# A change to a kernel

A Trainium2 kernel in raw Bass. Each change is traced through the code before it is run; then its result is given, and at the end why.

## The inputs

From the reference program:

~~~python
kernel_name = 'mk_adaln_d2_jaxref_r8_474e20'
~~~

The reference program's inputs, by name, type and shape:

~~~text
L0_attn_hidden_states: float32 [8, 256, 256]
L0_attn_W_DKV_w: float32 [64, 256]
L0_attn_W_DKV_b: float32 [64]
L0_attn_W_UK_w: float32 [2048, 64]
L0_attn_W_UK_b: float32 [2048]
L0_attn_W_UV_w: float32 [2048, 64]
L0_attn_W_UV_b: float32 [2048]
L0_attn_W_KR_w: float32 [64, 128]
L0_attn_W_KR_b: float32 [64]
L0_attn_W_DQ_w: float32 [192, 256]
L0_attn_W_DQ_b: float32 [192]
L0_attn_W_UQ_w: float32 [2048, 192]
L0_attn_W_UQ_b: float32 [2048]
L0_attn_W_QR_w: float32 [64, 128]
L0_attn_W_QR_b: float32 [64]
L0_attn_W_O_w: float32 [256, 2048]
L0_attn_W_O_b: float32 [256]
L0_ffn_router_w: float32 [8, 256]
L0_ffn_gate_w: float32 [8, 688, 256]
L0_ffn_up_w: float32 [8, 688, 256]
L0_ffn_down_w: float32 [8, 256, 688]
L0_c: float32 [8, 256]
L0_wmod: float32 [256, 1536]
L1_attn_Wc: float32 [256, 64]
L1_attn_bc: float32 [64]
L1_attn_Wcq: float32 [64, 256]
L1_attn_bcq: float32 [256]
L1_attn_Wqr: float32 [64, 128]
L1_attn_bqr: float32 [128]
L1_attn_Wckv: float32 [256, 64]
L1_attn_bckv: float32 [64]
L1_attn_Wck: float32 [64, 256]
L1_attn_bck: float32 [256]
L1_attn_Wkr: float32 [256, 128]
L1_attn_bkr: float32 [128]
L1_attn_Wv: float32 [64, 256]
L1_attn_bv: float32 [256]
L1_attn_Wo: float32 [256, 256]
L1_attn_bo: float32 [256]
L1_ffn_gate_w: float32 [256, 8]
L1_ffn_w_gate_up: float32 [8, 256, 1024]
L1_ffn_w_down: float32 [8, 512, 256]
L1_ffn_shared_gate_up: float32 [256, 1024]
L1_ffn_shared_down: float32 [512, 256]
L1_c: float32 [8, 256]
L1_wmod: float32 [256, 1536]
~~~

## The kernel

This version passes the check below. Parts that the changes do not touch are left out, as marked.

~~~python
from contextlib import ExitStack
import numpy as np
import concourse.bass as bass
from concourse import mybir
F32 = mybir.dt.float32
U32 = mybir.dt.uint32
ALU = mybir.AluOpType
ACT = mybir.ActivationFunctionType
AX = mybir.AxisListType.X
P = 128
NBATCH, SEQ, HID = 8, 256, 256
TOK = NBATCH * SEQ
TILES = TOK // P
TPB = SEQ // P
HC = HID // P
NH = 16
QC, KVC, D0 = 192, 64, 128
# ... lines 18 to 24 stand in the diff
F0C = 6
F1C = 4
NSPARSE = (2 * TOK + NE * (P - 1)) // P
EPS = 1e-5
SA, CA, GA, SB, CB, GB = range(6)
CT_SA, CT_CA = 0, 2
class Sems:
    def __init__(self, nc, ctx):
        self.nc, self.all = nc, []
        ctx.callback(self.free)
    def free(self):
        self.nc.clear_and_free_semaphores(self.all)
        self.nc.all_engine_barrier()
    def __call__(self, name):
        self.all.append(self.nc.alloc_semaphore(name))
        return self.all[-1]
class Steps:
    def __init__(self, eng, sem):
        self.eng, self.sem, self.base, self.n = eng, sem, 0, 0
    def start(self, base):
        self.base, self.n = base, 0
    def done(self, ins):
        self.n += 1
        ins.then_inc(self.sem, 1)
        self.eng.wait_ge(self.sem, self.base + self.n)
ROW_STEPS = 6
def row_scales(dve, own, sb, var_ready, root_done):
    var, rstd, t = sb["var"][:], sb["rstd"][:], sb["root"][:]
    for k in range(TILES):
        ins = dve.bn_stats(sb["stats"][:, k, :], sb["x"][:, k, :])
    own.done(ins)
    for k in range(TILES):
        ins = dve.bn_aggr(sb["mv"][:, k, :], sb["stats"][:, k, :])
    own.done(ins)
    dve.tensor_scalar(var, sb["mv"][:, :, 1], EPS, None, ALU.add).then_inc(var_ready, 1)
    dve.wait_ge(root_done, 1)
    own.done(dve.reciprocal(rstd, t))
    own.done(dve.tensor_tensor(t, rstd, rstd, ALU.mult))
    own.done(dve.tensor_tensor(t, t, var, ALU.mult))
    own.done(dve.tensor_scalar(t, t, -0.5, 1.5, ALU.mult, ALU.add))
    dve.tensor_tensor(rstd, rstd, t, ALU.mult).then_inc(root_done, 1)
    dve.wait_ge(root_done, 2)
def row_roots(act, sb, var_ready, root_done):
    act.wait_ge(var_ready, 1)
    act.activation(sb["root"][:], sb["var"][:], ACT.Sqrt).then_inc(root_done, 1)
def row(buf, k):
    return buf[:, bass.ds(k, 1), :].rearrange("p o c -> p (o c)")
def normalise(dve, sb, tile, xn):
    return dve.tensor_scalar(xn, sb["x"][:, bass.ds(tile, 1), :].rearrange("p o c -> p (o c)"),
                             sb["mv"][:, bass.ds(tile, 1), 0], sb["rstd"][:, bass.ds(tile, 1)], ALU.subtract, ALU.mult)
def setup(nc, io, sb, modd, xs_dram):
    with ExitStack() as ctx:
        cT = ctx.enter_context(nc.sbuf_tensor("cT", [P, 2, HC, NBATCH], F32))
        wmod = ctx.enter_context(nc.sbuf_tensor("wmod", [P, 2, HC, 6 * HID], F32))
        mod = ctx.enter_context(nc.sbuf_tensor("mod", [NBATCH, 2, 6 * HID], F32))
        zero = ctx.enter_context(nc.sbuf_tensor("zero", [P, 4 * HID], F32))
        ps = ctx.enter_context(nc.psum_tensor("mod_ps", [P, 8, 512], F32))
        sem = Sems(nc, ctx)
        loaded, ident_loaded, zeroed, cleared = sem("su_loaded"), sem("su_ident"), sem("su_zeroed"), sem("su_cleared")
        silu_done, mod_ps_done, mod_rows, mod_cols_ps, mod_cols, stored, own_s = (
# ... lines 85 to 87 left out
        def _(sp):
            sp.dma_start(cT[:], io["cT"]).then_inc(loaded, 16)
            sp.dma_start(wmod[:], io["wmod"]).then_inc(loaded, 16)
            sp.dma_start(sb["ident"][:], io["ident"]).then_inc(ident_loaded, 16)
            sp.dma_start(sb["x"][:], io["x"].rearrange("(t p) c -> p t c", p=P)).then_inc(ident_loaded, 16)
# ... lines 93 to 107 left out
        def _(act):
            act.wait_ge(loaded, 32)
            act.activation(cT[:], cT[:], ACT.Silu).then_inc(silu_done, 1)
        @block.tensor
        def _(pe):
            pe.wait_ge(silu_done, 1)
            for l in range(2):
                for n in range(3):
                    for c in range(HC):
                        last = pe.matmul(ps[0:NBATCH, 3 * l + n, :], cT[:, l, c, :], wmod[:, l, c, n * 512:(n + 1) * 512],
                                         start=(c == 0), stop=(c == HC - 1))
            last.then_inc(mod_ps_done, 1)
            pe.wait_ge(ident_loaded, 32)
            pe.wait_ge(mod_rows, 1)
            for l in range(2):
                for j in range(4):
                    src = mod[:, l, j * P:(j + 1) * P]
                    last = pe.transpose(ps[:, 6, (l * 4 + j) * NBATCH:(l * 4 + j + 1) * NBATCH], src, sb["ident"][0:NBATCH, 0:NBATCH])
            last.then_inc(mod_cols_ps, 1)
        @block.vector
        def _(dve):
# ... lines 129 to 148 left out
            dve.tensor_copy(sb["modT"][:].rearrange("p l j b -> p (l j b)"), ps[:, 6, 0:2 * 4 * NBATCH]).then_inc(mod_cols, 1)
            dve.wait_ge(mod_cols, 1)
STEPS = 8
def attention0(nc, io, sb, modd):
    with ExitStack() as ctx:
# ... lines 154 to 156 left out
        wlat = s("wlat", [P, HC, QC + 2 * KVC])
        blat = s("blat", [P, 3])
# ... lines 159 to 161 left out
        bo = s("bo", [P, HID])
        ps = ctx.enter_context(nc.psum_tensor("l0_ps", [P, 8, 512], F32))
        ident = sb["ident"]
        var_ready, root_done, own_s, zeroed, ga_loaded, xn_ready, unit_ps, unit_sb = (
            q("var_ready"), q("root_done"), q("own"), q("zeroed"), q("ga_loaded"), q("xn_ready"), q("unit_ps"), q("unit_sb"))
        scores, max_ready, exp_done, prob_ready, pT_ps, pT_act, pT_dve, ctx_ps, ctx_sb, out_ps, out_read = (
            q("scores"), q("max_ready"), q("exp_done"), q("prob_ready"), q("pT_ps"), q("pT_act"), q("pT_dve"), q("ctx_ps"), q("ctx_sb"),
            q("out_ps"), q("out_read"))
        with ExitStack() as pre:
# ... lines 171 to 173 left out
            wuq, wuk, wuv, woT = t("wuq", [P, NH, QC]), t("wuk", [P, NH, KVC]), t("wuv", [P, NH, KVC]), t("woT", [P, NH, HID])
            bup, bo_row, ones = t("bup", [P, 2, NH]), t("bo_row", [1, 2, HID]), t("ones", [1, P])
            loaded, onesd, fold_ps, fold_sb, bias_row, bias_ps = r("pw_loaded"), r("pw_ones"), r("fold_ps"), r("fold_sb"), r("bias_row"), r("bias_ps")
            block = pre.enter_context(nc.Block())
            @block.sync
            def _(sp):
                for dst, name in ((wuq, "l0_wuq"), (wuk, "l0_wuk"), (wuv, "l0_wuv"), (woT, "l0_woT"), (bup, "l0_bup"),
                                  (wlat, "l0_wlat"), (blat, "l0_blat")):
                    sp.dma_start(dst[:], io[name]).then_inc(loaded, 16)
                sp.dma_start(bo_row[:, 0, :], io["l0_bo"]).then_inc(loaded, 16)
            @block.tensor
            def _(pe):
                pe.wait_ge(loaded, 16 * 8)
                for h in range(NH):
# ... lines 188 to 194 left out
                for h in range(NH):
                    r0, c0 = (h % 2) * KVC, (h // 2 % 2) * HID
                    pe.matmul(ps[r0:r0 + KVC, h // 4, c0:c0 + HID], wuv[:, h, :], woT[:, h, :], start=True, stop=True)
                for h in range(NH):
                    ins = pe.matmul(ps[0:1, 5, 0:HID], bup[:, 1, h:h + 1], woT[:, h, :], start=(h == 0), stop=(h == NH - 1))
                ins.then_inc(fold_ps, 1)
                pe.wait_ge(bias_row, 1)
                pe.matmul(ps[:, 6, 0:HID], ones[:], bo_row[:, 1, :], start=True, stop=True).then_inc(bias_ps, 1)
            @block.vector
            def _(dve):
                dve.memset(ones[:], 1.0).then_inc(onesd, 1)
                dve.wait_ge(fold_ps, 1)
                dve.tensor_copy(aq[:, 0, :].rearrange("p (b c) -> p b c", b=2), ps[:, 0:2, :])
                dve.tensor_copy(aqb[:], ps[:, 4, 0:NH // 2])
# ... lines 209 to 211 left out
                dve.wait_ge(onesd, 1)
                dve.wait_ge(loaded, 16 * 8)
                dve.tensor_tensor(bo_row[:, 1, :], ps[0:1, 5, 0:HID], bo_row[:, 0, :], ALU.add).then_inc(bias_row, 1)
                dve.wait_ge(bias_ps, 1)
                dve.tensor_copy(bo[:], ps[:, 6, 0:HID])
        hT = s("hT", [P, HC, SEQ])
        xn = s("xn", [P, TPB, HID])
# ... lines 219 to 221 left out
        qT = s("qT", [P, 2, NH // 2, SEQ])
# ... lines 223 to 225 left out
        ctxT = s("ctxT", [P, 2, NH // 2 * P])
        ga = s("ga", [P, NBATCH, HID])
        y = s("y", [P, HID])
        S = lambda st: ps[:, 2 * (st % 2):2 * (st % 2) + 2, :]
        C, O, U = ps[:, 6, 0:2 * P], ps[:, 6, 2 * P:2 * P + HID], ps[:, 7, :]
        block = ctx.enter_context(nc.Block())
        ACT_UNITS, DVE_UNITS = (0, 1, 5, 6, 7), (2, 3, 4)
        def batches(eng, batch):
            batch(0, 0, True, False)
            with eng.Fori(0, NBATCH // 2 - 1) as k:
                batch(2 * k + 1, 1, False, False)
                batch(2 * k + 2, 0, False, False)
            batch(NBATCH - 1, 1, False, True)
        @block.sync
        def _(sp):
            sp.dma_start(ga[:], modd[0:1, :, GA * HID:(GA + 1) * HID].to_broadcast([P, NBATCH, HID])).then_inc(ga_loaded, 16)
            sp.wait_ge(ga_loaded, 16)
        @block.tensor
        def _(pe):
            def unit(i, u, b):
                if not (isinstance(i, int) and STEPS * i + u == 0):
                    pe.wait_ge(unit_sb, STEPS * i + u)
                if u == 0:
                    pe.wait_ge(xn_ready, i + 1)
                    for t in range(TPB):
                        for c in range(HC):
                            ins = pe.transpose(U[:, c * SEQ + t * P:c * SEQ + (t + 1) * P], xn[:, t, c * P:(c + 1) * P], ident[:])
                elif u == 1:
                    for c in range(HC):
                        pe.matmul(U[:, 0:SEQ], wlat[:, c, 0:P], hT[:, c, :], start=(c == 0), stop=(c == HC - 1))
                    for c in range(HC):
                        ins = pe.matmul(U[0:QC - P, SEQ:2 * SEQ], wlat[:, c, P:QC], hT[:, c, :], start=(c == 0), stop=(c == HC - 1))
                elif u == 2:
                    for c in range(HC):
                        ins = pe.matmul(U[:, 0:SEQ], wlat[:, c, QC:QC + P], hT[:, c, :], start=(c == 0), stop=(c == HC - 1))
                elif u == 3:
                    for t in range(TPB):
                        ins = pe.transpose(U[:, t * KVC:(t + 1) * KVC], ckv[0:KVC, b, 0, t * P:(t + 1) * P], ident[0:KVC, 0:KVC])
# ... lines 264 to 270 left out
            def score(st, b):
# ... lines 272 to 274 left out
                ins.then_inc(scores, 1)
            def out(n, half):
                pe.wait_ge(ctx_sb, n + 1)
                for p in range(NH // 2):
                    ins = pe.matmul(O, ctxT[:, half, p * P:(p + 1) * P], wvo[:, p, :], start=(p == 0), stop=(p == NH // 2 - 1))
                ins.then_inc(out_ps, 1)
            def batch(i, b, first, last):
                for st in range(STEPS):
                    n = STEPS * i + st
                    pe.wait_ge(prob_ready, n + 1)
                    for j in range(4):
                        for k in range(TPB):
                            ins = pe.transpose(ps[:, 4 + j // 2, ((j % 2) * TPB + k) * P:((j % 2) * TPB + k + 1) * P],
                                               prob[:, st % 2, j, k * P:(k + 1) * P], ident[:])
                    ins.then_inc(pT_ps, 1)
                    if st % 4 == 0 and not (first and st == 0):
                        out(n - 1, 1 - st // 4)
                    if not (last and st + 2 >= STEPS):
                        ahead = (st + 2) % STEPS
                        if ahead < 4:
                            pe.wait_ge(unit_sb, STEPS * (i + (st + 2) // STEPS) + 4 + ahead + 1)
                        pe.wait_ge(exp_done, n + 1)
                        score(ahead, (b + (st + 2) // STEPS) % 2)
                    if not last:
                        unit(i + 1, st, 1 - b)
                    pe.wait_ge(pT_act, n + 1)
                    pe.wait_ge(pT_dve, n + 1)
                    if not (first and st == 0):
                        pe.wait_ge(ctx_sb, n)
                    if st % 4 == 0 and not (first and st == 0):
                        pe.wait_ge(out_read, 2 * i + st // 4)
                    for j in range(4):
                        for k in range(TPB):
                            ins = pe.matmul(C[(j % 2) * KVC:(j % 2 + 1) * KVC, j // 2 * P:(j // 2 + 1) * P], ckvt[:, b, k, :],
                                            probT[:, j, k, :], start=(k == 0), stop=(k == TPB - 1))
                    ins.then_inc(ctx_ps, 1)
            pe.wait_ge(zeroed, 1)
            for u in range(STEPS):
                unit(0, u, 0)
            pe.wait_ge(unit_sb, STEPS)
            score(0, 0)
            score(1, 0)
            batches(pe, batch)
            out(STEPS * NBATCH - 1, 1)
        @block.scalar
        def _(act):
            def unit(i, u, b):
                act.wait_ge(unit_ps, STEPS * i + u + 1)
                if u == 0:
                    for c in range(HC):
                        ins = act.activation(hT[:, c, :], U[:, c * SEQ:(c + 1) * SEQ], ACT.Identity,
                                             scale=sb["modT"][:, 0, CT_CA + c, bass.ds(i, 1)], bias=sb["modT"][:, 0, CT_SA + c, bass.ds(i, 1)])
                elif u == 1:
                    act.activation(cq[:, 0, :], U[:, 0:SEQ], ACT.Identity, bias=blat[:, 0:1])
                    ins = act.activation(cq[0:QC - P, 1, :], U[0:QC - P, SEQ:2 * SEQ], ACT.Identity, bias=blat[0:QC - P, 1:2])
                else:
                    for n in range(2):
                        p = 2 * (u - 4) + n
                        ins = act.activation(qT[:, b, p, :], U[:, n * SEQ:(n + 1) * SEQ], ACT.Identity, bias=aqb[:, p:p + 1])
                ins.then_inc(unit_sb, 1)
            def exp(n, st):
                act.wait_ge(max_ready, n + 1)
                for j in range(4):
                    ins = act.activation(prob[:, st % 2, j, :], S(st)[:, j // 2, (j % 2) * SEQ:(j % 2 + 1) * SEQ], ACT.Exp,
                                         bias=mx[:, st % 2, j:j + 1], scale=SCALE0, accum_out=sums[:, st % 2, j:j + 1])
                ins.then_inc(exp_done, 1)
            def batch(i, b, first, last):
                for st in range(STEPS):
                    n = STEPS * i + st
                    act.wait_ge(pT_ps, n + 1)
                    act.activation(probT[:, 0:2, :, :].rearrange("p h k q -> p (h k q)"), ps[:, 4, :], ACT.Copy).then_inc(pT_act, 1)
                    if not (last and st + 2 >= STEPS):
                        exp(n + 2, st)
                    if not last and st in ACT_UNITS:
                        unit(i + 1, st, 1 - b)
            row_roots(act, sb, var_ready, root_done)
            for u in ACT_UNITS:
                unit(0, u, 0)
            exp(0, 0)
            exp(1, 1)
            batches(act, batch)
        @block.vector
        def _(dve):
            own = Steps(dve, own_s)
            def rows(i):
                for t in range(TPB):
                    ins = normalise(dve, sb, TPB * i + t, xn[:, t, :])
                ins.then_inc(xn_ready, 1)
            def unit(i, u, b):
                dve.wait_ge(unit_ps, STEPS * i + u + 1)
                if u == 2:
                    for h in range(2):
                        r = slice(h * KVC, (h + 1) * KVC)
                        ins = dve.tensor_scalar(ckv[r, b, h, :], U[r, 0:SEQ], blat[r, 2:3], None, ALU.add)
                elif u == 3:
                    ins = dve.tensor_copy(ckvt[:, b, :, :].rearrange("p t c -> p (t c)"), U[:, 0:TPB * KVC])
                else:
                    for n in range(2):
                        p = 2 * (u - 4) + n
                        ins = dve.tensor_scalar(qT[:, b, p, :], U[:, n * SEQ:(n + 1) * SEQ], aqb[:, p:p + 1], None, ALU.add)
                ins.then_inc(unit_sb, 1)
            def maxima(n, st):
                dve.wait_ge(scores, n + 1)
                own.done(dve.tensor_reduce(mx[:, st % 2, :], S(st).rearrange("p b (h k) -> p (b h) k", h=2), AX, ALU.max))
                dve.tensor_scalar(mx[:, st % 2, :], mx[:, st % 2, :], -SCALE0, None, ALU.mult).then_inc(max_ready, 1)
            def divide(n, st):
                dve.wait_ge(exp_done, n + 1)
                own.done(dve.reciprocal(rinv[:, st % 2, :], sums[:, st % 2, :]))
                for j in range(4):
                    ins = dve.tensor_scalar(prob[:, st % 2, j, :], prob[:, st % 2, j, :], rinv[:, st % 2, j:j + 1], None, ALU.mult)
# ... lines 385 to 388 left out
            def add_bias(tile):
                dve.wait_ge(out_ps, tile + 1)
                dve.tensor_tensor(y[:], O, bo[:], ALU.add).then_inc(out_read, 1)
            def residual(tile, i):
                x = row(sb["x"], tile)
                dve.wait_ge(out_read, tile + 1)
                own.done(dve.tensor_tensor(y[:], y[:], row(ga, i), ALU.mult))
                dve.tensor_tensor(x, x, y[:], ALU.add)
            def batch(i, b, first, last):
                if not first:
                    own.start(before + per_batch * (i - 1))
                for st in range(STEPS):
                    n = STEPS * i + st
                    if not (first and st == 0):
                        context(n - 1, st - 1)
                    if st == 0 and not last:
# ... lines 405 to 407 left out
                    if not (last and st == STEPS - 1):
                        divide(n + 1, st + 1)
                    finished = st % 4 == 0 and not (first and st == 0)
# ... lines 411 to 413 left out
                    if not (last and st + 2 >= STEPS):
# ... lines 415 to 417 left out
                    if not last and st in DVE_UNITS:
                        unit(i + 1, st, 1 - b)
                if not first:
                    assert last or own.n == per_batch, own.n
            dve.memset(ckv[:], 0.0).then_inc(zeroed, 1)
            row_scales(dve, own, sb, var_ready, root_done)
# ... lines 424 to 429 left out
            maxima(1, 1)
            divide(0, 0)
            per_batch = 2 * STEPS + 2
            before = own.n + per_batch - 1
            batches(dve, batch)
            context(STEPS * NBATCH - 1, STEPS - 1)
            add_bias(TILES - 1)
            residual(TILES - 1, NBATCH - 1)
def attention1(nc, io, sb, modd):
    with ExitStack() as ctx:
        s = lambda n, shape: ctx.enter_context(nc.sbuf_tensor(f"l1_{n}", shape, F32))
        sems = Sems(nc, ctx)
        q = lambda n: sems(f"l1_{n}")
        wlat = s("wlat", [P, HC, P])
# ... lines 444 to 538 stand in the diff
                                         scale=sb["modT"][:, 1, CT_CA + c, bass.ds(b, 1)], bias=sb["modT"][:, 1, CT_SA + c, bass.ds(b, 1)])
# ... lines 540 to 638 stand in the diff
    shared = TILES if l else 0
    nt = NSPARSE + shared
    FP = FC * P
    half = F // 2
    with ExitStack() as ctx:
        s = lambda n, shape, dt=F32: ctx.enter_context(nc.sbuf_tensor(f"m{l}_{n}", shape, dt))
        sems = Sems(nc, ctx)
        q = lambda n: sems(f"m{l}_{n}")
        wg, wu = s("wg", [P, HC, ne, F]), s("wu", [P, HC, ne, F])
        wd = s("wd", [P, ne * FC, HID])
        pos = s("pos", [P, 2, TILES], U32)
        prob = s("prob", [P, 2, TILES])
        eid = s("eid", [1, nt], U32)
        w_loaded = q("w_loaded")
        with ExitStack() as rc:
            t_ = lambda n, shape, dt=F32: rc.enter_context(nc.sbuf_tensor(f"r{l}_{n}", shape, dt))
# ... lines 655 to 660 left out
            var_ready, root_done = r("var_ready"), r("root_done")
            hT = t_("hT", [P, 2, HC, P])
# ... lines 663 to 671 left out
            ps = rc.enter_context(nc.psum_tensor(f"r{l}_ps", [P, 8, 512], F32))
            mods, shared_sent = [r("mods0"), r("mods1")], r("shared_sent")
            own_s, loaded, mods_free, h_ready, hT_ps, hT_sb, logits, masks, ranks, diff, e2, pos_ready, sent = (
                r("own"), r("loaded"), r("mods_free"), r("h_ready"), r("hT_ps"), r("hT_sb"), r("logits"), r("masks"),
# ... lines 676 to 678 left out
            def _(sp):
                sp.dma_start(wr[:], io[f"l{l}_wr"]).then_inc(loaded, 16)
                sp.dma_start(cst[:, 0:2 * P + 96], io["cst"]).then_inc(loaded, 16)
                sp.dma_start(wd[:], io[f"l{l}_wd"]).then_inc(w_loaded, 16)
                sp.dma_start(wg[:], io[f"l{l}_wg"]).then_inc(w_loaded, 16)
                sp.dma_start(wu[:], io[f"l{l}_wu"]).then_inc(w_loaded, 16)
# ... lines 685 to 691 left out
            def _(act):
                row_roots(act, sb, var_ready, root_done)
                with act.Fori(0, NBATCH) as i:
                    for t in range(TPB):
                        act.wait_ge(hT_ps, TPB * i + t + 1)
                        act.activation(hT[:, t, :, :].rearrange("p c q -> p (c q)"), ps[:, t, 0:HID], ACT.Copy).then_inc(hT_sb, 1)
                act.wait_ge(diff, 1)
                act.activation(sm[:, 3, :], sm[:, 2, :], ACT.Exp).then_inc(e2, 1)
            @block.tensor
            def _(pe):
                pe.wait_ge(loaded, 32)
                with pe.Fori(0, NBATCH) as i:
                    for t in range(TPB):
                        pe.wait_ge(h_ready, TPB * i + t + 1)
                        pe.wait_ge(hT_sb, TPB * i + t + 1)
                        for c in range(HC):
                            ins = pe.transpose(ps[:, t, c * P:(c + 1) * P], hcur[:, t, c * P:(c + 1) * P], sb["ident"][:])
                        ins.then_inc(hT_ps, 1)
                        pe.wait_ge(hT_sb, TPB * i + t + 3)
                        for c in range(HC):
                            ins = pe.matmul(ps[:, 2, bass.ds((TPB * i + t) * NE, NE)], hT[:, t, c, :], wr[:, c, :], start=(c == 0), stop=(c == HC - 1))
# ... lines 713 to 718 left out
            def _(dve):
                own = Steps(dve, own_s)
                dve.memset(rk[:, 0, :, :], 0.0).then_inc(mods_free, 2)
                dve.memset(rk[:, 1, :, :], 0.0).then_inc(hT_sb, 2)
                dve.wait_ge(loaded, 32)
                row_scales(dve, own, sb, var_ready, root_done)
                per = TPB * 2 * 2
                with dve.Fori(0, NBATCH // 2) as i:
                    own.start(per * i + ROW_STEPS)
                    for u in range(2):
                        dve.wait_ge(mods[u], 16 * i + 16)
                        for t in range(TPB):
# ... lines 731 to 734 left out
                            dve.wait_ge(hT_sb, tile + 1)
# ... lines 736 to 754 left out
                dve.tensor_tensor(v(4), v(2), v(3), ALU.add).then_inc(masks, 1)
                dve.tensor_tensor(sm[:, 2, :], sm[:, 1, :], sm[:, 0, :], ALU.subtract).then_inc(diff, 1)
# ... lines 757 to 794 left out
            def _(pool):
                with pool.Fori(0, NBATCH // 2) as i:
                    for u in range(2):
                        pool.wait_ge(mods_free, 2 * i + u + 1)
                        pool.dma_start(modb[:, u, :, :].rearrange("p k c -> p (k c)"),
                                       modd[l, bass.ds(2 * i + u, 1), SB * HID:(CB + 1) * HID].to_broadcast([P, 2 * HID])).then_inc(mods[u], 16)
# ... lines 801 to 806 left out
        with ExitStack() as ec:
            t_ = lambda n, shape, dt=F32: ec.enter_context(nc.sbuf_tensor(f"e{l}_{n}", shape, dt))
# ... lines 809 to 816 left out
            ps = ec.enter_context(nc.psum_tensor(f"e{l}_ps", [P, 8, 512], F32))
            pad_zero, x_loaded, xT_ps, xT_sb, g_ps, u_ps, silu_done, a_ready, aT_ps, aT_act, aT_dve, y_ps, y_sb, y_st = (
# ... lines 819 to 824 left out
            def _(sp):
# ... lines 826 to 830 left out
                with sp.Fori(0, (nt - 1) // 2) as i:
                    for u in (0, 1):
                        sp.wait_ge(xT_ps, 2 * i + u + 1)
                        load(2 * i + u + 2, u)
                        sp.wait_ge(y_sb, 2 * i + u + 2)
                        sp.dma_start(ys[bass.ds((2 * i + u) * P, P), :], yo[:, u, :]).then_inc(y_st[u], 16)
# ... lines 837 to 842 left out
            def _(pe):
                def rows(j, u, loads):
# ... lines 845 to 848 left out
                    ins.then_inc(xT_ps, 1)
# ... lines 850 to 859 left out
                def turn(j, u):
                    pe.wait_ge(a_ready, 2 * j + 4)
                    for k in range(FC):
                        ins = pe.transpose(ps[:, 4 + k // 4, (k % 4) * P:(k % 4 + 1) * P], a[:, u, k * P:(k + 1) * P], sb["ident"][:])
                    ins.then_inc(aT_ps, 1)
# ... lines 865 to 891 left out
            def _(act):
                def xt(j, u):
                    act.wait_ge(xT_ps, j + 1)
                    act.activation(xT[:, u, :, :].rearrange("p c q -> p (c q)"), ps[:, 6, 0:HID], ACT.Copy).then_inc(xT_sb, 1)
# ... lines 896 to 900 left out
                def at(j):
                    act.wait_ge(aT_ps, j + 1)
                    act.activation(aT[:, 0:NA, :].rearrange("p k q -> p (k q)"), ps[:, 4, 0:NA * P], ACT.Copy).then_inc(aT_act, 1)
# ... lines 904 to 915 left out
            def _(dve):
# ... lines 917 to 921 left out
                def mul(j, u):
                    for n in range(2):
                        dve.wait_ge(silu_done, 2 * j + n + 1)
                        dve.wait_ge(u_ps, 2 * j + n + 1)
                        dve.tensor_tensor(a[:, u, n * half:(n + 1) * half], sg[:, n * half:(n + 1) * half], ps[:, 2 + n, 0:half],
                                          ALU.mult).then_inc(a_ready, 1)
# ... lines 928 to 952 left out
        with ExitStack() as fc:
            t_ = lambda n, shape, dt=F32: fc.enter_context(nc.sbuf_tensor(f"c{l}_{n}", shape, dt))
# ... lines 955 to 961 left out
            gb_loaded, x_new, own_s, out_st = r("gb_loaded"), r("x_new"), r("own"), r("out_st")
            block = fc.enter_context(nc.Block())
            @block.sync
            def _(sp):
                sp.dma_start(gb[:], modd[l:l + 1, :, GB * HID:(GB + 1) * HID].to_broadcast([P, NBATCH, HID])).then_inc(gb_loaded, 16)
# ... lines 967 to 985 left out
            def _(dve):
                own = Steps(dve, own_s)
                dve.wait_ge(gb_loaded, 16)
                for t in range(TILES):
# ... lines 990 to 999 left out
                    dve.tensor_tensor(sb["x"][:, t, :], sb["x"][:, t, :], acc, ALU.add).then_inc(x_new, 1)
def program(nc, io, out):
    with ExitStack() as ctx:
        sb = {
            "x": ctx.enter_context(nc.sbuf_tensor("x_tok", [P, TILES, HID], F32)),
            "ident": ctx.enter_context(nc.sbuf_tensor("ident_sb", [P, P], F32)),
            "stats": ctx.enter_context(nc.sbuf_tensor("row_stats", [P, TILES, 6], F32)),
            "mv": ctx.enter_context(nc.sbuf_tensor("row_mv", [P, TILES, 2], F32)),
            "var": ctx.enter_context(nc.sbuf_tensor("row_var", [P, TILES], F32)),
            "root": ctx.enter_context(nc.sbuf_tensor("row_root", [P, TILES], F32)),
            "rstd": ctx.enter_context(nc.sbuf_tensor("row_rstd", [P, TILES], F32)),
            "modT": ctx.enter_context(nc.sbuf_tensor("modT", [P, 2, 4, NBATCH], F32)),
# ... lines 1012 to 1020 left out
def layout(i):
# ... lines 1022 to 1036 left out
    heads = lambda w: np.ascontiguousarray(w.reshape(NH, D0, -1).transpose(1, 0, 2))
# ... lines 1038 to 1057 left out
    wqkv = np.zeros((P, 896), f)
# ... lines 1059 to 1076 left out
def kernel(**inputs):
# ... lines 1078 to 1081 left out
    io = {k: nc.dram_tensor(f"in_{k}", v.shape, F32, kind="ExternalInput").ap() for k, v in arrays.items()}
# ... lines 1083 to 1086 left out
~~~

## The check

Each version is built for the chip and then run in the instruction-level simulator with its race detector on. The run must end, and the outputs must be finite and agree with the reference within bounds. A version can fail by a data race, a semaphore race, a deadlock, NaN or inf, wrong values, a read of memory that it has not written, or a refusal by the build. The simulator fills memory that was never written with NaN and refuses most reads of bytes that still belong to an earlier tile.

## Change 1, to the kernel above

~~~diff
--- before.py
+++ after.py
@@ -18,7 +18,7 @@
 SCALE0 = 1.0 / float(np.sqrt(D0))
 DH, DRH = 16, 8
 DQK = DH + DRH
-CH, POOL_S, POOL_V = 4, 1, 1
+POOL_S, POOL_V = 12, 11
 SCALE1 = 1.0 / float(np.sqrt(DH + DRH))
 NE = 8
 F0, F1 = 688, 512
@@ -444,95 +444,109 @@
         blat = s("blat", [P, 1])
         wqkv = s("wqkv", [P, 384 + 512])
         wkr = s("wkr", [P, HC, P])
-        btok = s("btok", [P, 1024])
+        btok = s("btok", [1, 1024])
+        bo = s("bo", [1, HID])
+        ones = s("ones", [1, P])
         wo = s("wo", [P, HC, HID])
         rope = s("rope", [P, 2, TPB, DRH])
-        bo = s("bo", [P, HID])
         ga = s("ga", [P, NBATCH, HID])
         shift = s("shift", [P, TILES])
         xn = s("xn", [P, HID])
         hT = s("hT", [P, HC, P])
         cT = s("cT", [P, P])
-        qk = s("qk", [P, 2, NH, DQK])
+        raw = s("raw", [P, 2, 2 * NH, DRH])
+        qk = s("qk", [P, 2, 2, NH, DQK])
         rt = s("rt", [P, 2, 2 * NH, DRH])
-        v = s("v", [P, DH, NH])
-        prod = s("prod", [P, CH, NH // CH, NH * DQK])
-        sc = s("sc", [P, NH, NH])
+        v = s("v", [P, TILES, DH, NH])
+        sprod = s("sprod", [P, 2, NH, NH * DQK])
+        vprod = s("vprod", [P, NH, DH * NH])
+        sc = s("sc", [P, 2, NH, NH])
         red = s("red", [P, 3, NH])
-        o = s("o", [P, NH, DH])
+        o = s("o", [P, NH * DH])
         oT = s("oT", [P, HC, P])
         y = s("y", [P, HID])
         ps = ctx.enter_context(nc.psum_tensor("l1_ps", [P, 8, 512], F32))
-        var_ready, root_done, shift_ready, loaded, own_s, pool_own = (
-            q("var_ready"), q("root_done"), q("shift_ready"), q("loaded"), q("own"), q("pool_own"))
-        xn_ready, xT_ps, hT_sb, lat_ps, lat_sb, tok_ps, tok_read, qk_ready = (
-            q("xn_ready"), q("xT_ps"), q("hT_sb"), q("lat_ps"), q("lat_sb"), q("tok_ps"), q("tok_read"), q("qk_ready"))
-        s_prod, s_red, sc_ready, exp_done, p_ready, v_prod, o_ready, oT_ps, oT_sb, out_ps, out_read = (
-            q("s_prod"), q("s_red"), q("sc_ready"), q("exp_done"), q("p_ready"), q("v_prod"), q("o_ready"), q("oT_ps"), q("oT_sb"),
-            q("out_ps"), q("out_read"))
+        var_ready, root_done, shift_ready, loaded, own_s, onesd = (
+            q("var_ready"), q("root_done"), q("shift_ready"), q("loaded"), q("own"), q("ones"))
+        xn_ready, xT_ps, hT_sb, lat_ps, lat_sb, tok_ps, tok_sb, qk_ready = (
+            q("xn_ready"), q("xT_ps"), q("hT_sb"), q("lat_ps"), q("lat_sb"), q("tok_ps"), q("tok_sb"), q("qk_ready"))
+        pool_sprod, dve_sprod, sc_ready, exp_done, p_ready, pool_vprod, o_ready, oT_ps, oT_sb, out_ps, out_read = (
+            q("pool_sprod"), q("dve_sprod"), q("sc_ready"), q("exp_done"), q("p_ready"), q("pool_vprod"), q("o_ready"), q("oT_ps"),
+            q("oT_sb"), q("out_ps"), q("out_read"))
         block = ctx.enter_context(nc.Block())
         LOADS = 9
         ident = sb["ident"]
-        HG = NH // CH
-        def pipeline(eng, first, both, last):
-            first(0)
-            with eng.Fori(0, TILES // 2 - 1) as i:
-                both(2 * i, 0, i)
-                both(2 * i + 1, 1, i)
-            both(TILES - 2, 0, NBATCH - 1)
-            last(TILES - 1)
-        def score_product(eng, c):
-            return eng.tensor_tensor(prod[:, c, :, :].rearrange("p i (j d) -> p i j d", j=NH),
-                                     qk[:, 0, c * HG:(c + 1) * HG, :].rearrange("p i (o d) -> p i o d", o=1).to_broadcast([P, HG, NH, DQK]),
-                                     qk[:, 1, :, :].rearrange("p (o j) d -> p o j d", o=1).to_broadcast([P, HG, NH, DQK]), ALU.mult)
-        def value_product(eng, c):
-            return eng.tensor_tensor(prod[:, c, :, 0:DH * NH].rearrange("p i (d j) -> p i d j", d=DH),
-                                     sc[:, c * HG:(c + 1) * HG, :].rearrange("p i (o j) -> p i o j", o=1).to_broadcast([P, HG, DH, NH]),
-                                     v[:].rearrange("p (o d) j -> p o d j", o=1).to_broadcast([P, HG, DH, NH]), ALU.mult)
+        def tiles(eng, turn):
+            for t in (0, 1):
+                turn(t, t, 0, t == 0, TILES)
+            with eng.Fori(1, TILES // 2 - 2) as i:
+                turn(2 * i, 0, i, False, TILES)
+                turn(2 * i + 1, 1, i, False, TILES)
+            for t in range(TILES - 4, TILES):
+                turn(t, t % 2, t // 2, False, TILES - 1 - t)
+        def score_product(eng, u, a, b):
+            n = b - a
+            return eng.tensor_tensor(sprod[:, u, a:b, :].rearrange("p i (j d) -> p i j d", j=NH),
+                                     qk[:, u, 0, a:b, :].rearrange("p i (o d) -> p i o d", o=1).to_broadcast([P, n, NH, DQK]),
+                                     qk[:, u, 1, :, :].rearrange("p (o j) d -> p o j d", o=1).to_broadcast([P, n, NH, DQK]), ALU.mult)
+        def value_product(eng, t, u, a, b):
+            n = b - a
+            return eng.tensor_tensor(vprod[:, a:b, :].rearrange("p i (d j) -> p i d j", d=DH),
+                                     sc[:, u, a:b, :].rearrange("p i (o j) -> p i o j", o=1).to_broadcast([P, n, DH, NH]),
+                                     v[:, bass.ds(t, 1), :, :].to_broadcast([P, n, DH, NH]), ALU.mult)
         @block.sync
         def _(sp):
-            for dst, name in ((wlat, "l1_wlat"), (blat, "l1_blat"), (wqkv, "l1_wqkv"), (wkr, "l1_wkr"), (wo, "l1_wo"), (rope, "l1_rope")):
+            for dst, name in ((wlat, "l1_wlat"), (blat, "l1_blat"), (wqkv, "l1_wqkv"), (wkr, "l1_wkr"), (wo, "l1_wo"), (rope, "l1_rope"),
+                              (btok, "l1_btok"), (bo, "l1_bo")):
                 sp.dma_start(dst[:], io[name]).then_inc(loaded, 16)
-            sp.dma_start(btok[:], io["l1_btok"].to_broadcast([P, 1024])).then_inc(loaded, 16)
-            sp.dma_start(bo[:], io["l1_bo"].to_broadcast([P, HID])).then_inc(loaded, 16)
             sp.dma_start(ga[:], modd[1:2, :, GA * HID:(GA + 1) * HID].to_broadcast([P, NBATCH, HID])).then_inc(loaded, 16)
         @block.tensor
         def _(pe):
             def front(t, u):
+                bank = 2 + 2 * u
                 pe.wait_ge(xn_ready, t + 1)
                 for c in range(HC):
                     ins = pe.transpose(ps[:, 0, c * P:(c + 1) * P], xn[:, c * P:(c + 1) * P], ident[:])
                 ins.then_inc(xT_ps, 1)
+                if not isinstance(t, int) or t > 1:
+                    pe.wait_ge(tok_sb, t - 1)
+                for n in range(2):
+                    pe.matmul(ps[:, bank + n, :], ones[:], btok[:, n * 512:(n + 1) * 512], start=True, stop=False)
                 pe.wait_ge(hT_sb, t + 1)
                 for c in range(HC):
                     ins = pe.matmul(ps[:, 1, 0:P], wlat[:, c, :], hT[:, c, :], start=(c == 0), stop=(c == HC - 1))
                 ins.then_inc(lat_ps, 1)
-                pe.wait_ge(tok_read, t + 1)
                 for c in range(HC):
-                    pe.matmul(ps[:, 2 + 2 * u, 384:512], hT[:, c, :], wkr[:, c, :], start=(c == 0), stop=(c == HC - 1))
+                    pe.matmul(ps[:, bank, 384:512], hT[:, c, :], wkr[:, c, :], start=False, stop=False)
                 pe.wait_ge(lat_sb, t + 1)
-                pe.matmul(ps[:, 2 + 2 * u, 0:384], cT[:], wqkv[:, 0:384], start=True, stop=True)
-                pe.matmul(ps[:, 3 + 2 * u, :], cT[:], wqkv[:, 384:896], start=True, stop=True).then_inc(tok_ps, 1)
-            def tail(t):
+                pe.matmul(ps[:, bank, 0:384], cT[:], wqkv[:, 0:384], start=False, stop=True)
+                pe.matmul(ps[:, bank + 1, :], cT[:], wqkv[:, 384:896], start=False, stop=True).then_inc(tok_ps, 1)
+            def tail(t, first):
                 pe.wait_ge(o_ready, t + 1)
                 for c in range(HC):
-                    ins = pe.transpose(ps[:, 6, c * P:(c + 1) * P], o[:, c * (NH // HC):(c + 1) * (NH // HC), :].rearrange("p i d -> p (i d)"), ident[:])
+                    ins = pe.transpose(ps[:, 6, c * P:(c + 1) * P], o[:, c * P:(c + 1) * P], ident[:])
                 ins.then_inc(oT_ps, 1)
+                if not first:
+                    pe.wait_ge(out_read, t)
+                pe.matmul(ps[:, 7, 0:HID], ones[:], bo[:], start=True, stop=False)
                 pe.wait_ge(oT_sb, t + 1)
-                pe.wait_ge(out_read, t + 1)
                 for c in range(HC):
-                    ins = pe.matmul(ps[:, 7, 0:HID], oT[:, c, :], wo[:, c, :], start=(c == 0), stop=(c == HC - 1))
+                    ins = pe.matmul(ps[:, 7, 0:HID], oT[:, c, :], wo[:, c, :], start=False, stop=(c == HC - 1))
                 ins.then_inc(out_ps, 1)
-            def both(t, u, b):
-                front(t + 1, 1 - u)
-                tail(t)
+            def turn(t, u, i, first, left):
+                if left >= 3:
+                    front(t + 3, 1 - u)
+                tail(t, first)
             pe.wait_ge(loaded, 16 * LOADS)
-            pipeline(pe, lambda t: front(t, 0), both, tail)
+            pe.wait_ge(onesd, 1)
+            for t in range(3):
+                front(t, t % 2)
+            tiles(pe, turn)
         @block.scalar
         def _(act):
-            def front(t, b):
-                act.activation(xn[:], sb["x"][:, bass.ds(t, 1), :].rearrange("p o c -> p (o c)"), ACT.Identity,
-                               scale=sb["rstd"][:, bass.ds(t, 1)], bias=shift[:, bass.ds(t, 1)]).then_inc(xn_ready, 1)
+            def front(t, u, b):
+                act.activation(xn[:], row(sb["x"], t), ACT.Identity, scale=sb["rstd"][:, bass.ds(t, 1)],
+                               bias=shift[:, bass.ds(t, 1)]).then_inc(xn_ready, 1)
                 act.wait_ge(xT_ps, t + 1)
                 for c in range(HC):
                     ins = act.activation(hT[:, c, :], ps[:, 0, c * P:(c + 1) * P], ACT.Identity,
@@ -540,99 +554,112 @@
                 ins.then_inc(hT_sb, 1)
                 act.wait_ge(lat_ps, t + 1)
                 act.activation(cT[:], ps[:, 1, 0:P], ACT.Identity, bias=blat[:]).then_inc(lat_sb, 1)
-            def middle(t):
+                act.wait_ge(tok_ps, t + 1)
+                if not isinstance(t, int) or t > 1:
+                    act.wait_ge(pool_sprod, t - 1)
+                    act.wait_ge(dve_sprod, t - 1)
+                bank = 2 + 2 * u
+                heads = lambda a: a.rearrange("p (h d) -> p h d", h=NH)
+                act.activation(qk[:, u, 0, :, 0:DH], heads(ps[:, bank, 0:256]), ACT.Copy)
+                act.activation(raw[:, u, :, :].rearrange("p h d -> p (h d)"), ps[:, bank, 256:512], ACT.Copy)
+                act.activation(qk[:, u, 1, :, 0:DH], heads(ps[:, bank + 1, 0:256]), ACT.Copy)
+                act.activation(v[:, bass.ds(t, 1), :, :].rearrange("p o d j -> p j (o d)"), heads(ps[:, bank + 1, 256:512]),
+                               ACT.Copy).then_inc(tok_sb, 1)
+            def exp(t, u):
                 act.wait_ge(sc_ready, t + 1)
-                act.activation(sc[:], sc[:], ACT.Exp, scale=SCALE1).then_inc(exp_done, 1)
-            def tail(t):
-                act.wait_ge(oT_ps, t + 2)
+                act.activation(sc[:, u, :, :], sc[:, u, :, :], ACT.Exp, scale=SCALE1).then_inc(exp_done, 1)
+            def turn(t, u, i, first, left):
+                if left >= 3:
+                    front(t + 3, 1 - u, i + (u + 3) // 2)
+                if left >= 1:
+                    exp(t + 1, 1 - u)
+                act.wait_ge(oT_ps, t + 1)
                 act.activation(oT[:].rearrange("p c q -> p (c q)"), ps[:, 6, 0:HID], ACT.Copy).then_inc(oT_sb, 1)
-            def both(t, u, b):
-                middle(t)
-                front(t + 1, b + u)
-                tail(t)
-            def last(t):
-                middle(t)
-                tail(t)
             act.wait_ge(loaded, 16 * LOADS)
             row_roots(act, sb, var_ready, root_done)
             act.wait_ge(shift_ready, 1)
-            pipeline(act, lambda t: front(t, 0), both, last)
+            for t in range(3):
+                front(t, t % 2, t // 2)
+            exp(0, 0)
+            tiles(act, turn)
         @block.gpsimd
         def _(pool):
-            with pool.Fori(0, TILES) as t:
+            def scores(t, u):
                 pool.wait_ge(qk_ready, t + 1)
-                for c in range(POOL_S):
-                    score_product(pool, c).then_inc(s_prod, 1)
+                if not isinstance(t, int) or t > 1:
+                    pool.wait_ge(sc_ready, t - 1)
+                score_product(pool, u, NH - POOL_S, NH).then_inc(pool_sprod, 1)
+            def turn(t, u, i, first, left):
                 pool.wait_ge(p_ready, t + 1)
-                for c in range(POOL_V):
-                    value_product(pool, c).then_inc(v_prod, 1)
+                value_product(pool, t, u, NH - POOL_V, NH).then_inc(pool_vprod, 1)
+                if left >= 2:
+                    scores(t + 2, u)
+            scores(0, 0)
+            scores(1, 1)
+            tiles(pool, turn)
         @block.vector
         def _(dve):
             own = Steps(dve, own_s)
-            per_tile = 6 + (CH > POOL_S) + (CH > POOL_V) + 1
+            def rotate(t, u):
+                dve.wait_ge(tok_sb, t + 1)
+                r = raw[:, u, :, :]
+                table = lambda n, a, b: rope[:, n, u:u + 1, a:b].to_broadcast([P, 2 * NH, b - a])
+                hf = DRH // 2
+                dve.tensor_tensor(rt[:, 0, :, :], r, table(0, 0, DRH), ALU.mult)
+                dve.tensor_tensor(rt[:, 1, :, 0:hf], r[:, :, hf:DRH], table(1, 0, hf), ALU.mult)
+                own.done(dve.tensor_tensor(rt[:, 1, :, hf:DRH], r[:, :, 0:hf], table(1, hf, DRH), ALU.mult))
+                dve.tensor_tensor(qk[:, u, :, :, DH:DQK].rearrange("p n h d -> p (n h) d"), rt[:, 0, :, :], rt[:, 1, :, :],
+                                  ALU.add).then_inc(qk_ready, 1)
+                dve.wait_ge(qk_ready, t + 1)
+                score_product(dve, u, 0, NH - POOL_S).then_inc(dve_sprod, 1)
+            def scores(t, u):
+                dve.wait_ge(dve_sprod, t + 1)
+                dve.wait_ge(pool_sprod, t + 1)
+                own.done(dve.tensor_reduce(sc[:, u, :, :], sprod[:, u, :, :].rearrange("p i (j d) -> p i j d", j=NH), AX, ALU.add))
+                own.done(dve.tensor_reduce(red[:, 0, :], sc[:, u, :, :], AX, ALU.max))
+                dve.tensor_tensor(sc[:, u, :, :], sc[:, u, :, :], each(0), ALU.subtract).then_inc(sc_ready, 1)
+            each = lambda k: red[:, k, :].rearrange("p (i o) -> p i o", o=1).to_broadcast([P, NH, NH])
+            def probabilities(t, u):
+                dve.wait_ge(exp_done, t + 1)
+                own.done(dve.tensor_reduce(red[:, 1, :], sc[:, u, :, :], AX, ALU.add))
+                own.done(dve.reciprocal(red[:, 2, :], red[:, 1, :]))
+                dve.tensor_tensor(sc[:, u, :, :], sc[:, u, :, :], each(2), ALU.mult).then_inc(p_ready, 1)
+            def values(t, u, first):
+                dve.wait_ge(p_ready, t + 1)
+                own.done(value_product(dve, t, u, 0, NH - POOL_V))
+                dve.wait_ge(pool_vprod, t + 1)
+                if not first:
+                    dve.wait_ge(oT_ps, t)
+                dve.tensor_reduce(o[:], vprod[:].rearrange("p i (d j) -> p (i d) j", d=DH), AX, ALU.add).then_inc(o_ready, 1)
             def output(t, b):
-                x = sb["x"][:, bass.ds(t, 1), :].rearrange("p o c -> p (o c)")
+                x = row(sb["x"], t)
                 dve.wait_ge(out_ps, t + 1)
-                dve.tensor_tensor(y[:], ps[:, 7, 0:HID], bo[:], ALU.add).then_inc(out_read, 1)
-                dve.wait_ge(out_read, t + 2)
-                own.done(dve.tensor_tensor(y[:], y[:], ga[:, bass.ds(b, 1), :].rearrange("p o c -> p (o c)"), ALU.mult))
+                dve.tensor_tensor(y[:], ps[:, 7, 0:HID], row(ga, b), ALU.mult).then_inc(out_read, 1)
+                dve.wait_ge(out_read, t + 1)
                 dve.tensor_tensor(x, x, y[:], ALU.add)
-            def heavy(t, u, pending):
-                own.start(ROW_STEPS if pending is None else per_tile * t + ROW_STEPS - 1)
-                bank = 2 + 2 * u
-                dve.wait_ge(tok_ps, t + 1)
-                heads = lambda a, w: a.rearrange("p (h d) -> p h d", d=w)
-                dve.tensor_tensor(qk[:, 0, :, 0:DH], heads(ps[:, bank, 0:256], DH), heads(btok[:, 0:256], DH), ALU.add)
-                dve.tensor_tensor(qk[:, :, :, DH:DQK], ps[:, bank, 256:512].rearrange("p (n h d) -> p n h d", n=2, d=DRH),
-                                  btok[:, 256:512].rearrange("p (n h d) -> p n h d", n=2, d=DRH), ALU.add)
-                dve.tensor_tensor(qk[:, 1, :, 0:DH], heads(ps[:, bank + 1, 0:256], DH), heads(btok[:, 512:768], DH), ALU.add)
-                own.done(dve.tensor_tensor(v[:].rearrange("p d j -> p j d"), heads(ps[:, bank + 1, 256:512], DH), heads(btok[:, 768:1024], DH), ALU.add))
-                r = qk[:].rearrange("p n h d -> p (n h) d")[:, :, DH:DQK]
-                cs = lambda n, a, b: rope[:, n, u:u + 1, a:b].to_broadcast([P, 2 * NH, b - a])
-                hf = DRH // 2
-                dve.tensor_tensor(rt[:, 0, :, :], r, cs(0, 0, DRH), ALU.mult)
-                dve.tensor_tensor(rt[:, 1, :, 0:hf], r[:, :, hf:DRH], cs(1, 0, hf), ALU.mult).then_inc(tok_read, 1)
-                own.done(dve.tensor_tensor(rt[:, 1, :, hf:DRH], r[:, :, 0:hf], cs(1, hf, DRH), ALU.mult))
-                own_ins = dve.tensor_tensor(r, rt[:, 0, :, :], rt[:, 1, :, :], ALU.add)
-                own_ins.then_inc(qk_ready, 1)
-                dve.wait_ge(qk_ready, t + 1)
-                for c in range(POOL_S, CH):
-                    ins = score_product(dve, c)
-                if POOL_S < CH:
-                    own.done(ins)
-                if pending is not None:
-                    output(*pending)
-                for c in [*range(POOL_S, CH), *range(POOL_S)]:
-                    if c < POOL_S:
-                        dve.wait_ge(s_prod, POOL_S * t + c + 1)
-                    ins = dve.tensor_reduce(sc[:, c * HG:(c + 1) * HG, :], prod[:, c, :, :].rearrange("p i (j d) -> p i j d", j=NH), AX, ALU.add)
-                own.done(ins)
-                row = lambda k: red[:, k, :].rearrange("p (i o) -> p i o", o=1).to_broadcast([P, NH, NH])
-                own.done(dve.tensor_reduce(red[:, 0, :], sc[:], AX, ALU.max))
-                dve.tensor_tensor(sc[:], sc[:], row(0), ALU.subtract).then_inc(sc_ready, 1)
-                dve.wait_ge(exp_done, t + 1)
-                own.done(dve.tensor_reduce(red[:, 1, :], sc[:], AX, ALU.add))
-                own.done(dve.reciprocal(red[:, 2, :], red[:, 1, :]))
-                dve.tensor_tensor(sc[:], sc[:], row(2), ALU.mult).then_inc(p_ready, 1)
-                dve.wait_ge(p_ready, t + 1)
-                for c in range(POOL_V, CH):
-                    ins = value_product(dve, c)
-                if POOL_V < CH:
-                    own.done(ins)
-                dve.wait_ge(oT_ps, t + 1)
-                for c in [*range(POOL_V, CH), *range(POOL_V)]:
-                    if c < POOL_V:
-                        dve.wait_ge(v_prod, POOL_V * t + c + 1)
-                    ins = dve.tensor_reduce(o[:, c * HG:(c + 1) * HG, :], prod[:, c, :, 0:DH * NH].rearrange("p i (d j) -> p i d j", d=DH), AX, ALU.add)
-                ins.then_inc(o_ready, 1)
-                assert own.n == per_tile - (pending is None), own.n
-            dve.memset(prod[:, 0, 0, 0:1], 0.0).then_inc(tok_read, 2)
-            dve.memset(prod[:, 0, 0, 1:2], 0.0).then_inc(out_read, 1)
-            dve.memset(prod[:, 0, 0, 2:3], 0.0).then_inc(oT_ps, 1)
+            def turn(t, u, i, first, left):
+                own.start(before + 6 * t)
+                if left >= 2:
+                    rotate(t + 2, u)
+                if not first:
+                    output(t - 1, i - (1 - u))
+                if left >= 1:
+                    scores(t + 1, 1 - u)
+                values(t, u, first)
+                if left >= 1:
+                    probabilities(t + 1, 1 - u)
+                assert left < 2 or own.n == 6, own.n
+            dve.memset(ones[:], 1.0).then_inc(onesd, 1)
             dve.wait_ge(loaded, 16 * LOADS)
             row_scales(dve, own, sb, var_ready, root_done)
             dve.scalar_tensor_tensor(shift[:], sb["mv"][:, :, 0], -1.0, sb["rstd"][:], ALU.mult, ALU.mult).then_inc(shift_ready, 1)
-            pipeline(dve, lambda t: heavy(t, 0, None), lambda t, u, b: heavy(t + 1, 1 - u, (t, b)), lambda t: output(t, NBATCH - 1))
+            rotate(0, 0)
+            rotate(1, 1)
+            scores(0, 0)
+            probabilities(0, 0)
+            before = own.n
+            tiles(dve, turn)
+            output(TILES - 1, NBATCH - 1)
 def mixture(nc, io, sb, modd, l, xs, ys, out):
     F, FC = ((F0, F0C), (F1, F1C))[l]
     ne = NE + l
~~~

### Trace

1. The diff, hunk by hunk.
 - Constants: `CH` is dropped; `POOL_S, POOL_V = 12, 11`.
 - Buffers: `btok` and `bo` shrink to one partition and `ones` is new. `raw`, `qk`, `sc` get two slots, `v` gets `TILES` slots. `prod` splits into `sprod` and `vprod`, and `o` goes flat.
 - Semaphores: `pool_own`, `tok_read`, `s_prod`, `s_red` and `v_prod` go. `onesd`, `tok_sb`, `pool_sprod`, `dve_sprod` and `pool_vprod` come.
 - `tiles` replaces `pipeline`. Loads are 8 plus `ga`.
 - Tensor: the front runs three tiles ahead, and biases enter through `ones` matmuls in banks 2 to 5 and bank 7.
 - Scalar: copies banks 2 to 5 out, runs `exp`, copies bank 6.
 - Pool: `scores` two tiles ahead, value product for the current tile.
 - Vector: `rotate`, `scores`, `probabilities`, `values`, `output` under `turn`, with step counts on `own`.

2. Trip structure. TOK is 2048, so TILES is 16. `tiles` gives t = 0, 1, then i = 1..5 with t = 2..11, then t = 12..15 with `left` = 3, 2, 1, 0. All 16 tiles are covered once. Front: 0..2 in the prologue, then `front(t + 3, 1 - u)` for t = 0..12, ending at 15. Slot parity: t = 12, u = 0 gives tile 15 in slot 1, correct.

3. Bias by matmul. `ones` is [1,128] and `btok` [1,1024], and the first matmul in each bank has `start=True` over all 512 columns. The `wkr` pair and the `wqkv` product follow with `start=False`. Does a later start clear the bits? None exists in that bank until the next tile, so all add to the bias; the Trainium skill's PSUM page says a matmul without the first flag adds where the bit is set. Columns 384:512 never get `stop=True`; that page says the last flag has no observable effect on hardware. `ones` is ready through `onesd`, and `btok` and `bo` through `loaded` at 144 (9 loads). Bank 7 works the same way.

4. PSUM reuse. Tile t writes bank 2+2u after `pe.wait_ge(tok_sb, t - 1)`; tile t-2 raised `tok_sb` to t-1 on its last copy. Bank 0 is guarded by `hT_sb`, bank 1 by `lat_sb`, bank 6 by `oT_sb`, and bank 7 by `out_read` at t, which `output(t-1)` raises. No gap.

5. Slots of `qk` and `raw`. The Scalar engine overwrites slot u for t after `pool_sprod` and `dve_sprod` reach t-1, the products of tile t-2. Vector reads `raw` earlier in the same rotate and waits on it through `own.done`. Rope columns of `qk` are written after `tok_sb` t+1, so both older products are finished by then.

6. `sprod`, `vprod`, `sc`, `o`. Pool writes `sprod` slot u for t after `sc_ready` t-1, raised after tile t-2's reduction. Pool writes `vprod` for t after `p_ready` t+1, which Vector raises after the `o` reduction of t-1. `sc` slot 1-u for tile t+1 was last read by the products of t-1, and `pool_vprod` t was waited in `values(t-1)`. `o` is overwritten after `oT_ps` t. Each holds.

7. Indices and shapes. Scalar batch for tile t+3: `i + (u + 3) // 2` gives i+1 for u = 0 and i+2 for u = 1, correct. Output batch: `i - (1 - u)` gives i-1 for tile 2i-1 and i for tile 2i, correct. The merges `(n h)` with stride 384 = 16*24 and `(i d)` with stride 256 = 16*16 are regular.

8. Cross-engine order at a middle turn T. Vector's `rotate(T+2)` needs Scalar's front of T+2, the first item of its turn T-1, and the Tensor front before tail(T-1). `output(T-1)` needs tail(T-1), hence `oT_sb` T, after `exp(T)`, whose `sc_ready` came in Vector's turn T-1. `probabilities(T+1)` needs Scalar's turn T, whose front needs `pool_sprod` T+2 from Pool's turn T-1. No cycle appears here.

9. Step counts on `own`. `done` increments and then waits for `self.base + self.n`. In the prologue, `row_scales` makes 6 steps, two rotates 2, `scores` 2 and `probabilities` 2. So `before = own.n` is 12 and the semaphore is 12.

10. A full turn: rotate 1, scores 2 (two `own.done` reductions), values 1, probabilities 2, output 0: six. `own.start(before + 6 * t)` therefore starts turn 0 at 12, turn 7 at 54 and turn 13 at 90. Turn 13 has `left` 2, so it still rotates tile 15, and the semaphore ends at 96.

11. Turn 14 has `left` = 16-1-14 = 1. Is the rotate step made? `if left >= 2:` is false, so it is skipped. Base is 12+84 = 96; scores 2, values 1, probabilities 2 bring the semaphore to 101, matching waits 97..101. The check `assert left < 2 or own.n == 6` says nothing for this turn.

12. Turn 15 calls `own.start(before + 6 * t)` without a condition, so base = 12+90 = 102. The semaphore holds 101. `values(15, 1, False)` does `own.done(value_product(...))`: the increment makes 102 and the wait asks for 103. Does another increment come? `own_s` is incremented only through `done` on the Vector queue, and that queue is standing at this wait. The remaining instructions, including `o_ready` 16, sit behind it. Tensor's tail(15) then waits for `o_ready` 16 for ever.

13. Weighing. Buffers, banks and indices hold on the printed lines; the miscount in the last turn is met on every schedule. The forecast is a hang in the last tile of layer 1's attention, with Vector waiting for 103 while the semaphore stays at 102.

Verdict before the run: it deadlocks (chance of passing: 3 in 100).

### Result

The version deadlocked.

~~~text
DeadlockException: Deadlock detected!
simulate(): machine quiescent with 22 timeline(s) still parked — deadlock:
  The program has branches, so an instruction said to be still to come may never run.
  Core 0: DVE is stuck at I-5059 (EventSemaphore, just before kernel.py:633): l1_own (Sem104) is 102 and must be >= 103. Everything found on this core that adds to it has run; DVE I-5056 (TensorTensor, kernel.py:494) is the last in program order.
  Core 0: SP is stuck at I-5077 (EventSemaphore, just after kernel.py:502): barrier_Pool_Activation_PE_DVE_SP_release (Sem97) is 0 and must be >= 1. PL I-5080 (EventSemaphore, just before kernel.py:36) would add 4, but comes 1 instruction after I-5079, where PL is stuck; 8 more instructions would add to it.
  Core 0: PL is stuck at I-5079 (EventSemaphore, just before kernel.py:36): 
~~~

## Trying a fix

Step 12 found this fault: DVE is stuck with `l1_own` at 102 against 103, and its last increment is the TensorTensor of `values(15, 1, False)`. The unconditional `own.start(before + 6 * t)` needs to follow the five steps of turn 14, as step 11 counts them.

~~~diff
--- before.py
+++ after.py
@@ -639,5 +639,6 @@
                 dve.tensor_tensor(x, x, y[:], ALU.add)
             def turn(t, u, i, first, left):
-                own.start(before + 6 * t)
+                if left >= 1:
+                    own.start(before + 6 * t)
                 if left >= 2:
                     rotate(t + 2, u)
~~~

Turn 15 now carries on from base 96 and count 5, so its only `own.done` raises the semaphore to 102 and waits for 102. Turns 0 to 14 keep their bases, and no buffer or space total changes. `output(TILES - 1, NBATCH - 1)` makes no counted step. The remaining risk is a race or wrong values that the deadlock hid, though steps 3 to 8 found none. Chance of passing: 88 in 100.

The patched version passed the check.

The run confirms the count: with the restart skipped when `left` is 0, the last wait is met and the whole check passes; the patched version was not run on a chip. The patch cures the fault. The wait still stands between the Vector engine's value product and its reduction, so no overlap and no part of the change is given up, and the printed code shows no other place to mend.

## Why change 1 failed

The rule comes from the code: a wait needs increments that add up to at least its target. Before the change, `assert own.n == per_tile - (pending is None), own.n` checked every `heavy` turn, and the final `output` carried on the count without a restart. A chip running the failing program would also hang, because the wait stands on the only queue that increments the semaphore (not run).

The trace in hindsight. The forecast was right. Steps 11 and 12 decided it, and they hold. The result settles the count. The deadlock message reports no fault in the bias matmuls, slots or bank reuse of steps 3 to 6, and the patched version keeps that code and passes, which settles those doubts only for the simulator.

To carry over. When a loop is peeled so that its last turns skip some work, recount the steps of every peeled turn against a base computed as a fixed number per turn. Check also which turns a relaxed assert no longer covers.
